# A change to a kernel

A Trainium2 kernel in raw Bass. Each change is traced through the code before it is run; then its result is given, and at the end why.

## The inputs

From the reference program:

~~~python
kernel_name = 'mk_perceiver_d1_seqx_r2_0c1513'
~~~

The reference program's inputs, by name, type and shape:

~~~text
x: float32 [16, 64, 512]
ctx_1024: float32 [16, 512, 512]
L0_xattn_Wq: float32 [512, 512]
L0_xattn_bq: float32 [512]
L0_xattn_Wk: float32 [512, 512]
L0_xattn_bk: float32 [512]
L0_xattn_Wv: float32 [512, 512]
L0_xattn_bv: float32 [512]
L0_xattn_Wo: float32 [512, 512]
L0_xattn_bo: float32 [512]
L0_attn_Wqkvg: float32 [2048, 512]
L0_attn_bqkvg: float32 [2048]
L0_attn_wave_frequency: float32 [16]
L0_attn_wave_damping: float32 [16]
L0_attn_wave_phase: float32 [16]
L0_attn_field_coupling: float32 [16, 16]
L0_attn_Wout: float32 [512, 512]
L0_attn_bout: float32 [512]
L0_ffn_W1: float32 [2048, 512]
L0_ffn_b1: float32 [2048]
L0_ffn_W2: float32 [512, 2048]
L0_ffn_b2: float32 [512]
~~~

## The kernel

This version passes the check below. Parts that the changes do not touch are left out, as marked.

~~~python
from contextlib import ExitStack
from concourse import bass, mybir
F32 = mybir.dt.float32
F32R = mybir.dt.float32r
I8 = mybir.dt.int8
ALU = mybir.AluOpType
ACT = mybir.ActivationFunctionType
AX = mybir.AxisListType
P = 128
B, T, D = 16, 64, 512
S = 512
SC = S // P
H = 16
HD = D // H
E8 = 8
G = 1024
FF = 2048
NT = B * T // P
DC = D // P
FC = FF // P
# ... lines 21 to 30 left out
NC = G // P
CT = NC + 1
def perceiver_kernel(nc, x, ctx, wq, wk, wv, woT, bo, wgT, bg, freq, damp, phase, coup, woutT, bout, w1T, w2T, b2,
                     small, out):
    st = ExitStack()
    with st:
        def sb(name, shape, dt=F32):
            return st.enter_context(nc.sbuf_tensor(name, shape, dt))
        def sem(name):
            return st.enter_context(nc.semaphore(name))
# ... lines 41 to 59 left out
        def f(ap):
            return ap.bitcast(F32)
# ... lines 62 to 69 left out
        lag_lo = sb("lag_lo", [P, T], F32R)
        lag_none = sb("lag_none", [P, T])
        rnorm = sb("rnorm", [P, H])
        mix_hi = sb("mix_hi", [P, P], F32R)
        mix_lo = sb("mix_lo", [P, P], F32R)
# ... lines 75 to 81 stand in the diff
        ln_ve = sb("ln_ve", [P, 3 * NT])
        ln_rs = sb("ln_rs", [P, 3 * NT])
        ln_nb = sb("ln_nb", [P, 3 * NT])
        neg_half = sb("neg_half", [P, 1])
        half_pi = sb("half_pi", [P, 1])
        b1c = sb("b1c", [P, FC])
        bqg = sb("bqg", [P, 2, DC])
# ... lines 89 to 97 left out
        wabs = sb("wabs", [P, 8])
        winv = sb("winv", [P, 4])
        (ctxr,), (wgraw,), (qfT, conv), (wst,) = region(
            [("ctxr", [P, 4, SC, D], F32)],
# ... lines 102 to 113 stand in the diff
             ("wv_hi", [P, DC, D], F32R), ("wv_lo", [P, DC, D], F32R)],
            [("toe_hi", [P, H, P], F32R), ("toe_lo", [P, H, P], F32R), ("woutraw", [P, DC, D], F32),
             ("bias_o", [P, D], F32)],
            [("wave_hi", [P, DC, B * T], F32R), ("wave_lo", [P, DC, B * T], F32R)])
        (m1_hi, m1_lo), (mt_hi, mt_lo), (wgq_hi, wgq_lo), (wout_hi, wout_lo) = region(
            [("m1_hi", [P, DC, D], F32R), ("m1_lo", [P, DC, D], F32R)],
            [("mt_hi", [P, 4, S], F32R), ("mt_lo", [P, 4, S], F32R)],
            [("wgq_hi", [P, DC, D], F32R), ("wgq_lo", [P, DC, D], F32R)],
            [("wout_hi", [P, DC, D], F32R), ("wout_lo", [P, DC, D], F32R)])
        (wkraw, wqraw), (qT,), (wgg_hi, wgg_lo) = region(
            [("wkraw", [P, DC, D], F32), ("wqraw", [P, DC, D], F32)],
            [("qT", [P, DC, B * T], F32)],
            [("wgg_hi", [P, DC, D], F32R), ("wgg_lo", [P, DC, D], F32R)])
        ((wvo_hi, wvo_lo, s_t, work, prob, at, amsb, amt_hi, amt_lo, qs),
         (k_raw, v_raw),
         (dep_hi, dep_lo, bkb, bvb),
# ... lines 130 to 136 stand in the diff
            [("dep_hi", [P, NT, D], F32R), ("dep_lo", [P, NT, D], F32R),
             ("bkb", [P, D], F32), ("bvb", [P, D], F32)],
            [("cvt_hi", [P, 2, D], F32R), ("cvt_lo", [P, 2, D], F32R), ("gate", [P, 2, D], F32),
             ("bias_2", [P, D], F32), ("w1s", [P, 2, DC, P], F32R), ("w2s", [P, 2, D], F32R),
             ("g32", [P, 2, D], F32), ("g_hi", [P, 2, D], F32R), ("g_lo", [P, 2, D], F32R)],
# ... lines 142 to 153 stand in the diff
        consts, par_in, tpos_ok = sem("consts"), sem("par_in"), sem("tpos_ok")
        ln_stats, ln_var, ln_rstd, ln_ready, xn_turned, xt_hi_ok, xt_lo_ok = map(sem, (
            "ln_stats", "ln_var", "ln_rstd", "ln_ready", "xn_turned", "xt_hi_ok", "xt_lo_ok"))
        m1_ps, m1_hi_ok, m1_lo_ok, wvo_ps, wvo_hi_ok, wvo_lo_ok = map(sem, (
            "m1_ps", "m1_hi_ok", "m1_lo_ok", "wvo_ps", "wvo_hi_ok", "wvo_lo_ok"))
        sums_ok, sumq_ok, qbias_ps, qbias_ok, u_ps, ctok_sum, ctok_ok, xbias_ps, xbias_ok, xres_ok = map(sem, (
            "sums_ok", "sumq_ok", "qbias_ps", "qbias_ok", "u_ps", "ctok_sum", "ctok_ok", "xbias_ps", "xbias_ok",
            "xres_ok"))
        abs_ok, abssum_ps, scale_ok, scaled_ok, tern_ok = map(sem, (
            "abs_ok", "abssum_ps", "scale_ok", "scaled_ok", "tern_ok"))
        q_ps, q_ok = sem("q_ps"), sem("q_ok")
        sp_u, lag_put, arg_ok, cos_ok, dec_ok, kern_ok, norm_ps, norm_ok = map(sem, (
# ... lines 166 to 177 stand in the diff
            "k_ps", "v_ps", "kb_ok", "kact_ok", "kfeat_ok", "vb_ok", "dep_ok", "dep_hi_ok", "dep_lo_ok"))
        wq_ps, qact_ok, qf_ok, wg_ps, gate_ok, qg_ok = map(sem, (
            "wq_ps", "qact_ok", "qf_ok", "wg_ps", "gate_ok", "qg_ok"))
        conv_odd_ok = sem("conv_odd_ok")
        toe_zero, toe_in, lag_ok, conv_ps, conv_ok, conv_turned, cvt_hi_ok, cvt_lo_ok, mixed, wave_ok, \
            wave_hi_ok, wave_lo_ok = map(sem, (
                "toe_zero", "toe_in", "lag_ok", "conv_ps", "conv_ok", "conv_turned", "cvt_hi_ok", "cvt_lo_ok",
                "mixed", "wave_ok", "wave_hi_ok", "wave_lo_ok"))
        wout_hi_ok, wout_lo_ok, bout_ok, out_ps, x2_ok, b2_ok = map(sem, (
            "wout_hi_ok", "wout_lo_ok", "bout_ok", "out_ps", "x2_ok", "b2_ok"))
        w1s_ok, w2s_ok, up_ps, gelu_ok, g_hi_ok, g_lo_ok, down_used, last_down, final_ok = map(sem, (
# ... lines 189 to 191 left out
        def rows(w):
            return w.rearrange("(c p) n -> p c n", p=P)
        def dep_view(buf, h):
            return buf[:, :, :].rearrange("p n (c h e) -> p n c h e", c=DC, h=H)[:, :, :, h, :]
        def token(t):
            return slice(t * P, t * P + P)
# ... lines 198 to 202 left out
            return n % DC, n // DC
        def q_bank(n):
# ... lines 205 to 210 stand in the diff
        def w_place(k, at):
            return at if k < 4 else at.rearrange("p (c n) -> p c n", c=4)
# ... lines 213 to 222 left out
        def ln2_xn(t):
            return xn[:, t % 2 if t >= 4 else 0, :]
        def piece(n):
            return n % DC, half(n // DC)
# ... lines 227 to 233 stand in the diff
        block = st.enter_context(nc.Block())
        @block.sync
        def _(sp):
            def first_loads(o):
                sp.dma_start(wqraw[:, o, :], rows(wq)[:, o, :]).then_inc(wqk_in[o], 16)
                sp.dma_start(wkraw[:, o, :], rows(wk)[:, o, :]).then_inc(wqk_in[o], 16)
                if o == 0:
                    sp.dma_start(cols[:, :, :], small[0]).then_inc(small_in, 16)
                    for n, a in enumerate((freq, damp, phase)):
                        sp.dma_start(wpar[:, n, :], a.partition_broadcast(P)).then_inc(par_in, 16)
                    sp.dma_start(cpl[0:H, :], coup).then_inc(par_in, 16)
                sp.dma_start(resid[:, 2 * o:2 * o + 2, :], x_v[:, 2 * o:2 * o + 2, :]).then_inc(x_in[o], 16)
            def abs_load(k):
                if k >= 3:
                    sp.wait_ge(abs_ok, k - 2)
                sp.dma_start(w_place(k, wab[:, k % 3, :]), w_chunk(k)).then_inc(wab_in[k % 3], 16)
            def ternary_load(k):
                sp.dma_start(w_place(k, wst[:, k % 4, :]), w_chunk(k)).then_inc(wst_in[k % 4], 16)
            for o in range(DC):
                first_loads(o)
            for k in range(3):
                abs_load(k)
# ... lines 256 to 274 stand in the diff
                    for m, part in enumerate((lag_hi, lag_lo)):
# ... lines 276 to 283 stand in the diff
            sp.dma_start(bvb[:, :], bg[1].partition_broadcast(P)).then_inc(kvb_in, 16)
            for k in range(2 * DC):
                if k < 4:
                    sp.wait_ge(wg_lo_ok[w_slot(k)], DC)
                else:
                    sp.wait_ge(tern_ok, k - 3)
                ternary_load(k)
            sp.wait_ge(v_ps, NT)
            sp.wait_ge(lag_put, 64)
# ... lines 293 to 306 left out
        def _(pool):
            steps = [0]
            def link(ins):
                steps[0] += 1
                ins.then_inc(pool_step, 1)
                pool.wait_ge(pool_step, steps[0])
            link(pool.memset(ident[:, :], 0.0))
            pool.affine_select(out=ident[:, :], in_=ident[:, :], compare_op=ALU.not_equal, fill=1.0, base=0,
                               pattern=[[-1, P]], channel_multiplier=1).then_inc(consts, 1)
            pool.memset(neg_half[:, :], -0.5).then_inc(consts, 1)
# ... lines 317 to 324 stand in the diff
            pool.wait_ge(tpos_ok, 2)
            pool.iota(tpos[:, NC:CT], pattern=[[1, 1]], base=T - 1, channel_multiplier=-1,
# ... lines 327 to 330 left out
            pool.tensor_scalar(tpos[:, :], tpos[:, :], 0.0, None, ALU.max).then_inc(tpos_ok, 1)
# ... lines 332 to 344 left out
            def attn_bias(t):
                if 0 <= t < NT:
                    pool.wait_ge(xbias_ok, 1)
                    pool.wait_ge(ln_ready, t + 1)
                    pool.tensor_tensor(resid[:, t, :], resid[:, t, :], xn[:, 1, :], ALU.add).then_inc(xres_ok, 1)
            def split_q(pair, b):
                if 0 <= pair < NT:
                    if pair:
                        pool.wait_ge(mt_used, 2 * DC * (pair - 1) + DC * (b + 1))
                    pool.wait_ge(q_ok, DC if pair < NT // 2 else 2 * DC)
                    src = qT[:, :, (2 * pair + b) * T:(2 * pair + b + 1) * T]
                    hi = qs[:, :, b, b * T:b * T + T]
                    lo = qs[:, :, b, (1 - b) * T:(1 - b) * T + T]
# ... lines 358 to 379 stand in the diff
            pool.wait_ge(k_ps, NT)
            pool.wait_ge(v_ps, NT)
            for m, buf in enumerate((toe_hi, toe_lo)):
                for q in range(2):
                    if m or q:
                        pool.wait_ge(toe_zero, 2 * m + q)
                    pool.memset(f(buf[q * T:q * T + T, :, q * T:q * T + T]), 0.0).then_inc(toe_zero, 1)
            pool.wait_ge(toe_zero, 4)
            pool.wait_ge(bout_in, 16)
            for t in range(NT):
                pool.tensor_tensor(resid[:, t, :], resid[:, t, :], bias_o[:, :], ALU.add).then_inc(bout_ok, 1)
# ... lines 391 to 416 left out
        def _(act):
# ... lines 418 to 466 left out
            abs_part(3)
            q_part(3)
# ... lines 469 to 475 stand in the diff
            abs_part(5)
            q_part(5)
# ... lines 478 to 480 left out
            def split_hi(n, hi, a, b):
                act.wait_ge(wg_in[n], 16)
                act.activation(hi[:, a:b, :], wgraw[:, w_slot(n), a:b, :], ACT.Copy).then_inc(wg_hi_ok[n], b - a)
            for i in range(NT + 1):
                def mt_hi_part(j):
                    g = 2 * DC * i + j
                    if i < NT:
                        act.wait_ge(ctx_turned, g + 1)
# ... lines 489 to 514 stand in the diff
                        if p:
                            act.wait_ge(exp_ok, p)
                            act.wait_ge(topk, 8 * p - 6)
                        to = slice(par * T, par * T + T)
                        act.activation(s_t[to, :], bank[2 + par][(1 - par) * T:(2 - par) * T, :],
                                       ACT.Copy).then_inc(cross_ok, 1)
                def keep_exp(p):
                    if 0 <= p < NT:
                        act.wait_ge(nmax_ok, p + 1)
# ... lines 524 to 539 stand in the diff
                            act.wait_ge(att_ps, p - (p == NT - 1))
# ... lines 541 to 559 stand in the diff
                if i == 2:
                    wvo_hi_part(3)
# ... lines 562 to 564 left out
                p = i - 4
                if 0 <= p < 4:
# ... lines 567 to 610 stand in the diff
            ln2_apply(7)
            xt_part(NT + 6, 6, ln2_bank(6))
            xt_part(NT + 7, 7, ln2_bank(7))
            def scale_part(k):
# ... lines 615 to 617 left out
                act.activation(v, v, ACT.Copy, scale=winv[:, 2 + k // 4:3 + k // 4]).then_inc(scaled_ok, 1)
            for t in range(NT):
# ... lines 620 to 624 left out
                act.activation(xn[:, t % 2, :], k_raw[:, t, :], ACT.Exp).then_inc(kact_ok, 1)
# ... lines 626 to 628 left out
                act.wait_ge(dep_ok, t + 1)
# ... lines 630 to 636 stand in the diff
                act.activation(qfT[:, c, tokens], bank[4 + n % 4][:, :], ACT.Relu, bias=bqg[:, 0, c:c + 1],
# ... lines 638 to 694 left out
        def _(dve):
# ... lines 696 to 771 left out
            for part in (PI_HI, PI_MID, PI_LO):
                link(dve.scalar_tensor_tensor(out=targ[:, :, :], in0=turns[:, :, :], scalar=-part,
                                              in1=targ[:, :, :], op0=ALU.mult, op1=ALU.add))
            absolute(targ[:, :, :], targ[:, :, :]).then_inc(arg_ok, 1)
            dve.wait_ge(cexp_ok, 1)
            link(dve.reciprocal(rinv[0:H, 0:1], rsum[0:H, :]))
# ... lines 778 to 784 stand in the diff
                dve.wait_ge(u_ps, 1)
# ... lines 786 to 789 left out
            def xbias_sum():
                dve.wait_ge(wo_in, 16)
# ... lines 792 to 854 left out
            def split_lo(n, lo, hi):
                for c in range(DC):
                    dve.wait_ge(wg_hi_ok[n], c + 1)
                    dve.tensor_tensor(lo[:, c, :], wgraw[:, w_slot(n), c, :], f(hi[:, c, :]),
                                      ALU.subtract).then_inc(wg_lo_ok[n], 1)
            def add_att(p):
                dve.wait_ge(xres_ok, p + 1)
                dve.wait_ge(att_ps, p + 1)
                dve.wait_ge(rinv_ok, p + 1)
                dve.scalar_tensor_tensor(out=resid[:, p, :], in0=att_bank(p)[:, :], scalar=rinv[:, p:p + 1],
                                         in1=resid[:, p, :], op0=ALU.mult, op1=ALU.add).then_inc(x1_ok, 1)
# ... lines 866 to 868 left out
            for i in range(NT + 1):
# ... lines 870 to 875 left out
                def top8(p, k):
                    if 0 <= p < NT:
# ... lines 878 to 884 left out
                        dve.match_replace(work[:, :], mx8[:, k, :], src[:, :], GONE).then_inc(topk, 1)
                def sum_rows(p, par):
                    if 0 <= p < NT:
                        rows64 = slice(par * T, par * T + T)
                        dve.wait_ge(cross_ok, 2 * p + 1 + par)
# ... lines 890 to 900 stand in the diff
                        dve.tensor_tensor(amt_part(p, 1), bank[7][:, :], f(amt_part(p, 0)),
                                          ALU.subtract).then_inc(amt_lo_ok, 1)
                mt_lo_part(0)
                if i == 1:
# ... lines 905 to 912 stand in the diff
                sum_rows(i - 1, 1)
                mt_lo_part(2)
                if 0 <= i - 1 < NT:
                    dve.wait_ge(scores_ok, 2 * i)
# ... lines 917 to 939 left out
                if i >= 3:
                    add_att(i - 3)
                p = i - 1
                if 0 <= p < NT:
                    dve.wait_ge(kept_ok, p + 1)
# ... lines 945 to 965 stand in the diff
            dve.wait_ge(att_ps, NT)
            def deposit(t):
                dve.wait_ge(dep_hi_ok, t + 1)
                dve.tensor_tensor(dep_lo[:, t, :], xn[:, t % 2, :], f(dep_hi[:, t, :]),
                                  ALU.subtract).then_inc(dep_lo_ok, 1)
            for t in range(NT):
                feat = xn[:, t % 2, :]
                dve.wait_ge(k_ps, t + 1)
                dve.tensor_tensor(k_raw[:, t, :], bank[2 * (t % 2)][:, :], bkb[:, :], ALU.add).then_inc(kb_ok, 1)
# ... lines 975 to 1063 left out
        def _(pe):
# ... lines 1065 to 1068 left out
            def turn(to, tile):
                for c in range(DC):
                    ins = pe.transpose(to[:, token(c)], tile[:, token(c)], ident[:, :])
                return ins
            def m1_step(o):
                pe.wait_ge(wqk_in[o], 32)
                for e in range(DC):
                    ins = pe.matmul(bank[e][:, :], wqraw[:, o, token(e)], wkraw[:, o, :], start=(o == 0),
                                    stop=(o == DC - 1))
                    if o == DC - 1:
                        ins.then_inc(m1_ps, 1)
            def turn_first(t):
                pe.wait_ge(ln_ready, t + 1)
                if t >= 4:
                    pe.wait_ge(xt_lo_ok, t - 1)
# ... lines 1084 to 1090 stand in the diff
            pe.wait_ge(sums_ok, DC)
            pe.wait_ge(xt_lo_ok, 1)
            for e in range(DC):
                pe.matmul(bank[4][:, e:e + 1], sum_k[:, token(e)], ones[:, :], start=True, stop=True)
            pe.matmul(bank[4][:, DC:DC + 1], bqk1[:, :].to_broadcast([P, P]), ones[:, :], start=True,
                      stop=True).then_inc(qbias_ps, 1)
            def q_product(n):
# ... lines 1098 to 1102 left out
                for e in range(DC):
                    if n == 0:
                        pe.wait_ge(m1_lo_ok, e + 1)
                    ins = three(q_bank(n)[:, :], m1_hi[:, e, token(d)], m1_lo[:, e, token(d)], xt_hi[:, e, half(h)],
# ... lines 1107 to 1140 left out
            def wvo_step(d, vs):
# ... lines 1142 to 1151 left out
                for v in vs:
                    ins = pe.matmul(wvo_bank(d)[:, :], wvraw[:, v, token(d)], woraw[:, v, :], start=(v == 0),
# ... lines 1154 to 1176 left out
            def k_product(t):
# ... lines 1178 to 1182 left out
                for d in range(DC):
                    if t == 0:
                        pe.wait_ge(wg_lo_ok[0], d + 1)
                    ins = three(bank[2 * (t % 2)][:, :], xt_hi[:, d, token(t)], xt_lo[:, d, token(t)], wk_hi[:, d, :],
                                wk_lo[:, d, :], d == 0, d == DC - 1)
                ins.then_inc(k_ps, 1)
            def v_product(t):
                if t >= 2:
                    pe.wait_ge(vb_ok, t - 1)
                if t == 0:
                    pe.wait_ge(x1_ok, NT - 1)
                for d in range(DC):
                    if t == 0:
                        pe.wait_ge(wg_lo_ok[1], d + 1)
                    ins = three(bank[2 * (t % 2) + 1][:, :], xt_hi[:, d, token(t)], xt_lo[:, d, token(t)],
                                wv_hi[:, d, :], wv_lo[:, d, :], d == 0, d == DC - 1)
                ins.then_inc(v_ps, 1)
            for i in range(NT + 1):
                def chunk(j):
# ... lines 1202 to 1208 stand in the diff
                        if g >= 4:
                            pe.wait_ge(mt_lo_ok, g - 3 if early else g - 1)
# ... lines 1211 to 1217 stand in the diff
                        pair, par, d = g // (2 * DC), g // DC % 2, g % DC
                        pe.wait_ge(mt_lo_ok, g + 1)
                        if d == 0:
                            pe.wait_ge(qs_ok, 4 * pair + 2 * par + 2)
                            if g == 0:
                                pe.wait_ge(q_ok, 2 * DC)
                            if pair:
                                pe.wait_ge(scores_ok, 2 * pair - 1 + par)
# ... lines 1226 to 1259 stand in the diff
                            pe.wait_ge(amt_lo_ok, pair + 1)
                            if pair == NT - 2:
                                pe.wait_ge(mt_lo_ok, 2 * DC * NT)
                            elif pair:
                                pe.wait_ge(x1_ok, min(pair, NT - 2))
                        for d in steps:
                            ins = three(att_bank(pair)[:, :], amt_part(pair, 0)[:, token(d)],
                                        amt_part(pair, 1)[:, token(d)], wvo_hi[:, d, :], wvo_lo[:, d, :], d == 0,
                                        d == DC - 1)
                        if steps[-1] == DC - 1:
                            ins.then_inc(att_ps, 1)
                def turn_prob(pair):
                    if 0 <= pair < NT:
                        pe.wait_ge(kept_ok, pair + 1)
# ... lines 1274 to 1280 stand in the diff
                g0 = 2 * DC * i
                ahead = 3 if i < 2 else 2
# ... lines 1283 to 1289 left out
                if i == 2:
                    turn_prob(0)
# ... lines 1292 to 1305 stand in the diff
                    continue
# ... lines 1307 to 1353 stand in the diff
            project(7, (0, 1, 2, 3))
            k_product(1)
# ... lines 1356 to 1364 left out
            def features(to, hi, lo, n):
                c, tokens = piece(n)
                for d in range(DC):
                    ins = three(to, hi[:, d, token(c)], lo[:, d, token(c)], xt_hi[:, d, tokens], xt_lo[:, d, tokens],
# ... lines 1369 to 1383 left out
            def wave_out(t):
# ... lines 1385 to 1391 left out
                for c in range(DC):
                    ins = three(bank[4 + t % 2][:, :], wave_hi[:, c, token(t)], wave_lo[:, c, token(t)],
# ... lines 1394 to 1404 left out
            for n in range(2 * DC + 1):
                if n < 2 * DC:
# ... lines 1407 to 1415 left out
                    for k in range(4):
                        ins = pe.transpose(bank[n % 2][:, token(k)], conv[:, 4 * h + k, token(c)], ident[:, :])
# ... lines 1418 to 1431 left out
            def down(n):
# ... lines 1433 to 1438 left out
                for k in range(4):
# ... lines 1440 to 1444 left out
                    ins = pe.matmul(to, g_hi[:, n % 2, token(k)], w2s[:, n % 2, :], start=False, stop=(c == FC - 1))
# ... lines 1446 to 1449 left out
            for n in range(2 * FC + 1):
                if n < 2 * FC:
# ... lines 1452 to 1455 left out
                    for d in range(DC):
                        pe.matmul(bank[n % 2][:, :], w1s[:, n % 2, d, :], xt_lo[:, d, half(n // FC)], start=(d == 0),
                                  stop=False)
                        ins = pe.matmul(bank[n % 2][:, :], w1s[:, n % 2, d, :], xt_hi[:, d, half(n // FC)],
# ... lines 1460 to 1465 left out
def kernel(x, ctx_1024, L0_xattn_Wq, L0_xattn_bq, L0_xattn_Wk, L0_xattn_bk, L0_xattn_Wv, L0_xattn_bv, L0_xattn_Wo,
# ... lines 1467 to 1494 left out
    ins = {}
    for name, v in arrays.items():
        arrays[name] = v = np.ascontiguousarray(v)
        ins[name] = nc.dram_tensor(name, v.shape, mybir.dt.from_np(v.dtype), kind="ExternalInput").ap()
    out = nc.dram_tensor("out", (B, T, D), F32, kind="ExternalOutput").ap()
    small = [ins.pop(n) for n in ("attn_bias_cols", "b1_cols", "wave_bias_cols")]
    perceiver_kernel(nc, small=small, out=out, **ins)
    r = run_bass_kernel_spmd(nc, [arrays], core_ids=[0])
    return r.results[0]["out"]
~~~

## The check

Each version is built for the chip and then run in the instruction-level simulator with its race detector on. The run must end, and the outputs must be finite and agree with the reference within bounds. A version can fail by a data race, a semaphore race, a deadlock, NaN or inf, wrong values, a read of memory that it has not written, or a refusal by the build. The simulator fills memory that was never written with NaN and refuses most reads of bytes that still belong to an earlier tile.

## Change 1, to the kernel above

~~~diff
--- before.py
+++ after.py
@@ -75,7 +75,6 @@
         ident = sb("ident", [P, P])
         ones = sb("ones", [P, 1])
         mask8 = sb("mask8", [P, E8])
-        fold = sb("fold", [P, T])
         xn = sb("xn", [P, 2, D])
         ln_s = sb("ln_s", [P, 3 * NT, 6])
         ln_mv = sb("ln_mv", [P, 3 * NT, 2])
@@ -102,12 +101,11 @@
             [("wgraw", [P, 4, DC, D], F32)],
             [("qfT", [P, DC, B * T], F32), ("conv", [P, NT, D], F32)],
             [("wst", [P, 4, FF], F32)])
-        (nat_hi, nat_lo), \
-            (early_hi, xn4, early_lo, xn2, targ, tdec, habs, cpr, wpar, wtmp, cpl, tpos), \
+        (ctx2,), \
+            (xn6, targ, tdec, habs, cpr, wpar, wtmp, cpl, tpos), \
             (wk_hi, wk_lo, wv_hi, wv_lo), (toe_hi, toe_lo, woutraw, bias_o), (wave_hi, wave_lo) = region(
-            [("nat_hi", [P, 2, SC, D], F32R), ("nat_lo", [P, 2, SC, D], F32R)],
-            [("early_hi", [P, SC, D], F32), ("xn4", [P, 4, D], F32), ("early_lo", [P, SC, D], F32),
-             ("xn2", [P, 2, D], F32), ("targ", [P, H, CT], F32), ("tdec", [P, H, CT], F32), ("habs", [P, H, NC], F32),
+            [("ctx2", [P, 4, SC, D], F32)],
+            [("xn6", [P, NT - 2, D], F32), ("targ", [P, H, CT], F32), ("tdec", [P, H, CT], F32), ("habs", [P, H, NC], F32),
              ("cpr", [P, P], F32), ("wpar", [P, 3, H], F32), ("wtmp", [P, 6, H], F32), ("cpl", [P, H], F32),
              ("tpos", [P, CT], F32)],
             [("wk_hi", [P, DC, D], F32R), ("wk_lo", [P, DC, D], F32R),
@@ -130,7 +128,7 @@
          (cvt_hi, cvt_lo, gate, bias_2, w1s, w2s, g32, g_hi, g_lo),
          (wab, turns, sum_k, sum_q, bias_x)) = region(
             [("wvo_hi", [P, DC, D], F32R), ("wvo_lo", [P, DC, D], F32R),
-             ("s_t", [P, S], F32), ("work", [P, S], F32), ("prob", [P, S], F32), ("at", [P, 2, SC, P], F32R),
+             ("s_t", [P, S], F32), ("work", [P, S], F32), ("prob", [P, S], F32), ("at", [P, 2, SC, T], F32),
              ("amsb", [P, D], F32), ("amt_hi", [P, D], F32R), ("amt_lo", [P, D], F32R),
              ("qs", [P, DC, 2, P], F32R)],
             [("k_raw", [P, NT, D], F32), ("v_raw", [P, NT, D], F32)],
@@ -142,12 +140,12 @@
             [("wab", [P, 3, FF], F32), ("turns", [P, H, CT], F32), ("sum_k", [P, D], F32), ("sum_q", [P, D], F32),
              ("bias_x", [P, D], F32)])
         bank = [st.enter_context(nc.psum_tensor(f"bank{n}", [P, 512], F32)) for n in range(8)]
-        small_in, tab_in, bo_in, wo_in, wv_in = map(sem, ("small_in", "tab_in", "bo_in", "wo_in", "wv_in"))
+        small_in, bo_in, wo_in, wv_in = map(sem, ("small_in", "bo_in", "wo_in", "wv_in"))
         wst_in = [sem(f"wst_in{n}") for n in range(4)]
         wab_in = [sem(f"wab_in{n}") for n in range(3)]
         wqk_in = [sem(f"wqk_in{n}") for n in range(DC)]
         x_in = [sem(f"x_in{n}") for n in range(4)]
-        ctx_in = [sem(f"ctx_in{n}") for n in range(4)]
+        ctx_in = [sem(f"ctx_in{n}") for n in range(8)]
         kvb_in, wout_in, bout_in, b2_in, stored = map(sem, ("kvb_in", "wout_in", "bout_in", "b2_in", "stored"))
         wg_in = [sem(f"wg_in{n}") for n in range(4)]
         pool_step, dve_step = sem("pool_step"), sem("dve_step")
@@ -166,12 +164,11 @@
             "sp_u", "lag_put", "arg_ok", "cos_ok", "dec_ok", "kern_ok", "norm_ps", "norm_ok"))
         cmax_ok, cexp_ok, cpr_ok, coup_ps, mix_ok = map(sem, ("cmax_ok", "cexp_ok", "cpr_ok", "coup_ps", "mix_ok"))
         ctx_turned, mt_hi_ok, mt_lo_ok, mt_used = map(sem, ("ctx_turned", "mt_hi_ok", "mt_lo_ok", "mt_used"))
-        nat_hi_ok, nat_lo_ok, qs_ok, cross_ok, scores_ok = map(sem, (
-            "nat_hi_ok", "nat_lo_ok", "qs_ok", "cross_ok", "scores_ok"))
+        qs_ok, cross_ok, scores_ok = map(sem, ("qs_ok", "cross_ok", "scores_ok"))
         topk, nmax_ok, exp_ok, kept_ok, rinv_ok = map(sem, (
             "topk", "nmax_ok", "exp_ok", "kept_ok", "rinv_ok"))
-        prob_turned, at_hi_ok, at_lo_ok, am_ps, am_ok, amt_ps, amt_hi_ok, amt_lo_ok, att_ps, x1_ok = map(sem, (
-            "prob_turned", "at_hi_ok", "at_lo_ok", "am_ps", "am_ok", "amt_ps", "amt_hi_ok", "amt_lo_ok",
+        prob_turned, at_ok, am_ps, am_ok, amt_ps, amt_hi_ok, amt_lo_ok, att_ps, x1_ok = map(sem, (
+            "prob_turned", "at_ok", "am_ps", "am_ok", "amt_ps", "amt_hi_ok", "amt_lo_ok",
             "att_ps", "x1_ok"))
         wg_hi_ok, wg_lo_ok = ([sem(f"wg_{part}_ok{n}") for n in range(4)] for part in ("hi", "lo"))
         k_ps, v_ps, kb_ok, kact_ok, kfeat_ok, vb_ok, dep_ok, dep_hi_ok, dep_lo_ok = map(sem, (
@@ -205,6 +202,8 @@
             return bank[n % 4]
         def ctx_bank(g):
             return bank[(6, 7, 0, 1)[g % 4]] if g < 4 * DC else bank[g % 2]
+        def ctx_tile(b):
+            return (ctxr if b % 8 < 4 else ctx2)[:, b % 4, :, :]
         def w_chunk(k):
             q = k % 4
             return rows(w1T)[:, q, :] if k < 4 else rows(w2T)[:, 4 * q:4 * q + 4, :]
@@ -227,7 +226,7 @@
         def down_bank(t):
             return 4 + t if t < 4 else t - 2
         def first_xn(t):
-            return xn4[:, t, :] if t < 4 else xn2[:, t - 4, :] if t < 6 else xn[:, t - 6, :]
+            return xn6[:, t, :] if t < NT - 2 else xn[:, t - NT + 2, :]
         lags = nc.dram_tensor("lags", (2, H, 2 * T), F32, kind="Internal").ap()
         def wvo_bank(d):
             return bank[4 + d % 2]
@@ -256,19 +255,21 @@
             sp.dma_start(woraw[:, :, :], rows(woT)).then_inc(wo_in, 16)
             sp.dma_start(bias_x[:, :], bo.partition_broadcast(P)).then_inc(bo_in, 16)
             for b in range(B):
-                for c in range(SC):
-                    if b >= 4:
-                        sp.wait_ge(ctx_turned, DC * (b - 3))
-                        sp.wait_ge(nat_lo_ok, SC * (b - 4) + c + 1)
-                    sp.dma_start(ctxr[:, b % 4, c, :], rows(ctx[b])[:, c, :]).then_inc(ctx_in[b % 4], 16)
+                if b == 4:
+                    sp.wait_ge(ctok_ok, 1)
+                    sp.wait_ge(mix_ok, 1)
+                    sp.wait_ge(norm_ok, 1)
+                if b >= 8:
+                    sp.wait_ge(am_ps, b // 2 - 3)
+                sp.dma_start(ctx_tile(b), rows(ctx[b])).then_inc(ctx_in[b % 8], 16)
                 if b == 1:
                     for k in range(3, 2 * DC):
                         if k == 2 * DC - 2:
                             sp.dma_start(wvraw[:, :, :], rows(wv)).then_inc(wv_in, 16)
                         abs_load(k)
                 if b == 3:
-                    sp.dma_start(b1c[:, :], small[1]).then_inc(tab_in, 16)
-                    sp.dma_start(bqg[:, :, :], small[2]).then_inc(tab_in, 16)
+                    sp.dma_start(b1c[:, :], small[1]).then_inc(small_in, 16)
+                    sp.dma_start(bqg[:, :, :], small[2]).then_inc(small_in, 16)
                 if b == 4:
                     sp.wait_ge(lag_ok, 2)
                     sp.wait_ge(tpos_ok, 5)
@@ -276,8 +277,7 @@
                         sp.dma_start(lags[m, :, T:2 * T], lag_none[0:H, :]).then_inc(lag_put, 16)
                         sp.dma_start(lags[m, :, 0:T], f(part[0:H, :])).then_inc(lag_put, 16)
             for s, n in enumerate((2, 3, 0, 1)):
-                sp.wait_ge(ctx_turned, DC * (B - 3 + s))
-                sp.wait_ge(nat_lo_ok, SC * (B - 3 + s))
+                sp.wait_ge(am_ps, 5 + s // 2)
                 sp.dma_start(wgraw[:, s, :, :], rows(wgT[n])).then_inc(wg_in[n], 16)
             sp.wait_ge(att_ps, NT - 1)
             sp.dma_start(bkb[:, :], bg[0].partition_broadcast(P)).then_inc(kvb_in, 16)
@@ -317,8 +317,6 @@
             pool.memset(half_pi[:, :], TWO_PI / 4).then_inc(consts, 1)
             pool.memset(ones[:, :], 1.0).then_inc(consts, 1)
             pool.wait_ge(consts, 4)
-            pool.tensor_tensor(fold[:, :], ident[:, 0:T], ident[:, T:P], ALU.add).then_inc(consts, 1)
-            pool.wait_ge(consts, 5)
             pool.memset(lag_none[:, :], 0.0).then_inc(tpos_ok, 1)
             pool.iota(tpos[:, 0:NC], pattern=[[P, NC]], base=0, channel_multiplier=1,
                       allow_small_or_imprecise_dtypes=True).then_inc(tpos_ok, 1)
@@ -358,22 +356,12 @@
                     pool.tensor_scalar(hi, src, 1.0, 0.0, ALU.mult, ALU.add).then_inc(qs_ok, 1)
                     pool.wait_ge(qs_ok, 4 * pair + 2 * b + 1)
                     pool.tensor_tensor(lo, src, f(hi), ALU.subtract).then_inc(qs_ok, 1)
-            def nat_lo_part(pair, par):
-                if 0 <= pair < NT:
-                    b = 2 * pair + par
-                    for c in range(SC):
-                        pool.wait_ge(nat_hi_ok, SC * b + c + 1)
-                        pool.tensor_tensor(nat_lo[:, par, c, :], ctxr[:, b % 4, c, :], f(nat_hi[:, par, c, :]),
-                                           ALU.subtract).then_inc(nat_lo_ok, 1)
             split_q(0, 0)
             for i in range(NT + 1):
                 split_q(i, 1)
                 if 0 <= i - 4 < 4:
                     rstd(NT + i - 4)
-                if i != 1:
-                    nat_lo_part(max(i - 1, 0), 0)
                 split_q(i + 1, 0)
-                nat_lo_part(i - 1, 1)
                 attn_bias(i - 1)
             for t in range(4, NT):
                 rstd(NT + t)
@@ -469,7 +457,7 @@
             act.wait_ge(dec_ok, 1)
             act.activation(tdec[:, :, :], tdec[:, :, :], ACT.Exp, scale=-1.0).then_inc(cos_ok, 1)
             act.wait_ge(arg_ok, 1)
-            act.wait_ge(consts, 5)
+            act.wait_ge(consts, 4)
             act.activation(targ[:, :, :], targ[:, :, :], ACT.Sin, bias=half_pi[:, :], scale=-1.0).then_inc(cos_ok, 1)
             abs_part(4)
             q_part(4)
@@ -489,26 +477,12 @@
                         if g >= 4:
                             act.wait_ge(mt_used, g - 3)
                         act.activation(mt_hi[:, g % 4, :], ctx_bank(g)[:, :], ACT.Copy).then_inc(mt_hi_ok, 1)
-                def am_part(pair, par):
+                def am_part(pair):
                     if 0 <= pair < NT:
-                        b = 2 * pair + par
-                        act.wait_ge(am_ps, b + 1)
-                        if b:
-                            act.wait_ge(amt_ps, b)
-                        act.activation(amsb[:, :], bank[4 + par][:, :], ACT.Copy).then_inc(am_ok, 1)
-                def nat_hi_part(pair, par, cs):
-                    if 0 <= pair < NT:
-                        b = 2 * pair + par
-                        if cs[0] == 0:
-                            act.wait_ge(ctx_in[b % 4], 64 * (b // 4 + 1))
-                            if b >= 2:
-                                act.wait_ge(am_ps, b - 1)
-                            elif b == 1:
-                                act.wait_ge(ctok_ok, 1)
-                                act.wait_ge(mix_ok, 1)
-                                act.wait_ge(norm_ok, 1)
-                        for c in cs:
-                            act.activation(nat_hi[:, par, c, :], ctxr[:, b % 4, c, :], ACT.Copy).then_inc(nat_hi_ok, 1)
+                        act.wait_ge(am_ps, pair + 1)
+                        if pair:
+                            act.wait_ge(amt_ps, pair)
+                        act.activation(amsb[:, :], bank[5][:, :], ACT.Copy).then_inc(am_ok, 1)
                 def cross(p, par):
                     if 0 <= p < NT:
                         act.wait_ge(mt_used, 2 * DC * p + DC * (par + 1))
@@ -524,16 +498,16 @@
                         if p:
                             act.wait_ge(prob_turned, p)
                         act.activation(prob[:, :], s_t[:, :], ACT.Exp, bias=nmax[:, :], scale=SCALE).then_inc(exp_ok, 1)
-                def at_hi_part(p):
+                def at_part(p):
                     if 0 <= p < NT:
                         act.wait_ge(prob_turned, p + 1)
                         if p:
-                            act.wait_ge(am_ps, 2 * p)
-                        act.activation(at[:, :, :, 0:T], bank[4][:, :].rearrange("p (c b n) -> p b c n", c=SC, b=2),
-                                       ACT.Copy).then_inc(at_hi_ok, 1)
+                            act.wait_ge(am_ps, p)
+                        act.activation(at[:, :, :, :], bank[4][:, :].rearrange("p (c b n) -> p b c n", c=SC, b=2),
+                                       ACT.Copy).then_inc(at_ok, 1)
                 def amt_hi_part(p):
                     if 0 <= p < NT:
-                        act.wait_ge(amt_ps, 2 * p + 2)
+                        act.wait_ge(amt_ps, p + 1)
                         if p == NT - 2:
                             act.wait_ge(mt_used, 2 * DC * NT)
                         elif p:
@@ -541,19 +515,14 @@
                         act.activation(amt_part(p, 0), bank[7][:, :], ACT.Copy).then_inc(amt_hi_ok, 1)
                 if i == NT:
                     cross(NT - 1, 1)
-                    nat_hi_part(NT - 1, 0, (0, 1))
-                    am_part(NT - 2, 0)
-                    nat_hi_part(NT - 1, 0, (2, 3))
-                    am_part(NT - 2, 1)
+                    am_part(NT - 2)
                     keep_exp(NT - 1)
                     amt_hi_part(NT - 2)
-                    nat_hi_part(NT - 1, 1, (0, 1))
-                    nat_hi_part(NT - 1, 1, (2, 3))
                     continue
                 mt_hi_part(0)
                 if i in (1, 2):
                     wvo_hi_part(2 * i - 2)
-                at_hi_part(i - 2)
+                at_part(i - 2)
                 mt_hi_part(1)
                 cross(i - 1, 1)
                 mt_hi_part(2)
@@ -567,44 +536,36 @@
                     if p:
                         act.wait_ge(xn_turned, NT + p)
                     ln_apply(NT + p, p, xn[:, 0, :])
-                if i != 1:
-                    nat_hi_part(max(i - 1, 0), 0, (0, 1))
                 keep_exp(i - 1)
                 mt_hi_part(4)
-                am_part(i - 2, 0)
-                if i != 1:
-                    nat_hi_part(max(i - 1, 0), 0, (2, 3))
+                am_part(i - 2)
                 mt_hi_part(5)
                 if i == 1:
                     wvo_hi_part(1)
-                nat_hi_part(i - 1, 1, (0, 1))
                 mt_hi_part(6)
-                am_part(i - 2, 1)
                 p = i - 4
                 if 0 <= p < 4:
                     xt_part(NT + p, p, bank[4])
                 mt_hi_part(7)
-                nat_hi_part(i - 1, 1, (2, 3))
                 amt_hi_part(i - 2)
                 if i == NT - 1:
-                    at_hi_part(NT - 2)
+                    at_part(NT - 2)
                 cross(i, 0)
             def ln2_apply(t):
                 act.wait_ge(xn_turned, NT + (4 if t < 6 else t - 1))
                 ln_apply(NT + t, t, ln2_xn(t))
-            at_hi_part(NT - 1)
-            act.wait_ge(mt_used, 4 * B)
-            split_hi(2, wgq_hi, 0, DC)
-            am_part(NT - 1, 0)
+            at_part(NT - 1)
             split_hi(0, wk_hi, 0, DC // 2)
-            am_part(NT - 1, 1)
             split_hi(0, wk_hi, DC // 2, DC)
+            am_part(NT - 1)
             amt_hi_part(NT - 1)
             ln2_apply(4)
             ln2_apply(5)
             split_hi(1, wv_hi, 0, DC)
             xt_part(NT + 4, 4, ln2_bank(4))
             xt_part(NT + 5, 5, ln2_bank(5))
+            act.wait_ge(mt_used, 4 * B)
+            split_hi(2, wgq_hi, 0, DC)
             ln2_apply(6)
             act.wait_ge(qs_ok, 4 * NT)
             split_hi(3, wgg_hi, 0, DC)
@@ -630,7 +591,7 @@
                 act.activation(dep_hi[:, t, :], xn[:, t % 2, :], ACT.Copy).then_inc(dep_hi_ok, 1)
             act.wait_ge(wg_lo_ok[2], DC)
             act.wait_ge(wg_lo_ok[3], DC)
-            act.wait_ge(tab_in, 32)
+            act.wait_ge(small_in, 48)
             for n in range(2 * DC):
                 c, tokens = piece(n)
                 act.wait_ge(wq_ps, n + 1)
@@ -778,7 +739,7 @@
             link(dve.tensor_scalar(cpl[0:H, :], cpl[0:H, :], rinv[0:H, 0:1], None, ALU.mult))
             dve.tensor_copy(cpr[0:H, :].rearrange("p (h e) -> p h e", e=E8),
                             cpl[0:H, :].unsqueeze(2).to_broadcast([H, H, E8])).then_inc(cpr_ok, 1)
-            dve.wait_ge(consts, 5)
+            dve.wait_ge(consts, 4)
             dve.tensor_reduce(mask8[:, :], ident[:, :].rearrange("p (h e) -> p e h", e=E8), AX.X,
                               ALU.add).then_inc(cpr_ok, 1)
             def token_part(t):
@@ -890,11 +851,6 @@
                         dve.scalar_tensor_tensor(out=s_t[rows64, :], in0=bank[2 + par][rows64, :],
                                                  scalar=ctok[rows64, p:p + 1], in1=s_t[rows64, :], op0=ALU.add,
                                                  op1=ALU.add).then_inc(scores_ok, 1)
-                def at_lo_part(p):
-                    if 0 <= p < NT:
-                        dve.wait_ge(at_hi_ok, p + 1)
-                        dve.tensor_tensor(at[:, :, :, T:P], bank[4][:, :].rearrange("p (c b n) -> p b c n", c=SC, b=2),
-                                          f(at[:, :, :, 0:T]), ALU.subtract).then_inc(at_lo_ok, 1)
                 def amt_lo_part(p):
                     if 0 <= p < NT:
                         dve.wait_ge(amt_hi_ok, p + 1)
@@ -905,8 +861,6 @@
                     scales()
                 if i in (1, 2):
                     wvo_lo_part(2 * i - 2)
-                if i < NT:
-                    at_lo_part(i - 2)
                 mt_lo_part(1)
                 if 0 <= i - 4 < 4:
                     ln2_stats(i - 4)
@@ -945,21 +899,19 @@
                     dve.reciprocal(rinv[:, p:p + 1], rsum[:, :]).then_inc(rinv_ok, 1)
                 if i < NT:
                     amt_lo_part(i - 2)
-                if i == NT - 1:
-                    at_lo_part(NT - 2)
                 sum_rows(i, 0)
-            at_lo_part(NT - 1)
             ln2_stats(4)
             ln2_stats(5)
-            split_lo(2, wgq_lo, wgq_hi)
-            dve.wait_ge(am_ps, B)
+            dve.wait_ge(am_ps, NT - 1)
             split_lo(0, wk_lo, wk_hi)
+            add_att(6)
             amt_lo_part(NT - 1)
-            add_att(6)
             ln2_stats(6)
             xt_lo_part(NT + 4, 4, ln2_bank(4))
             xt_lo_part(NT + 5, 5, ln2_bank(5))
+            dve.wait_ge(am_ps, NT)
             split_lo(1, wv_lo, wv_hi)
+            split_lo(2, wgq_lo, wgq_hi)
             add_att(7)
             ln2_stats(7)
             dve.wait_ge(kvb_in, 32)
@@ -1084,7 +1036,7 @@
                 turn(turn_bank(t), first_xn(t)).then_inc(xn_turned, 1)
             for o in range(DC - 1):
                 m1_step(o)
-            pe.wait_ge(consts, 5)
+            pe.wait_ge(consts, 4)
             for t in range(4):
                 turn_first(t)
             m1_step(DC - 1)
@@ -1202,7 +1154,7 @@
                     if i < NT:
                         b, d, g = 2 * i + j // DC, j % DC, 2 * DC * i + j
                         if d == 0:
-                            pe.wait_ge(ctx_in[b % 4], 64 * (b // 4 + 1))
+                            pe.wait_ge(ctx_in[b % 8], 16 * (b // 8 + 1))
                         early = g < 4 * DC
                         if g < 2:
                             pe.wait_ge(xbias_ok if g else mix_ok, 1)
@@ -1211,7 +1163,7 @@
                         elif g >= 2:
                             pe.wait_ge(q_ok, g + 3)
                         for c in range(SC):
-                            ins = pe.transpose(ctx_bank(g)[:, token(c)], ctxr[:, b % 4, c, token(d)], ident[:, :])
+                            ins = pe.transpose(ctx_bank(g)[:, token(c)], ctx_tile(b)[:, c, token(d)], ident[:, :])
                         ins.then_inc(ctx_turned, 1)
                 def score(g):
                     if 0 <= g < 2 * DC * NT:
@@ -1226,34 +1178,26 @@
                         pe.matmul(bank[2 + par][:, :], qs[:, d, par, :], mt_lo[:, g % 4, :], start=(d == 0), stop=False)
                         pe.matmul(bank[2 + par][:, :], qs[:, d, par, :], mt_hi[:, g % 4, :], start=False,
                                   stop=(d == DC - 1)).then_inc(mt_used, 1)
-                def weigh(pair, par, part):
+                def weigh(pair, cs):
                     if 0 <= pair < NT:
-                        b = 2 * pair + par
-                        if part == 0:
-                            pe.wait_ge(at_lo_ok, pair + 1)
-                            if b == 1:
+                        if cs[0] == 0:
+                            pe.wait_ge(at_ok, pair + 1)
+                            if pair == 0:
                                 pe.wait_ge(wvo_lo_ok, DC)
-                            if b >= 2:
-                                pe.wait_ge(am_ok, b - 1)
-                        pe.wait_ge(nat_lo_ok, SC * b + 2 * part + 2)
-                        for c in (2 * part, 2 * part + 1):
-                            pe.matmul(bank[4 + par][:, :], at[:, par, c, :], nat_lo[:, par, c, :], start=(c == 0),
-                                      stop=False)
-                            ins = pe.matmul(bank[4 + par][:, :], at[:, par, c, :], nat_hi[:, par, c, :], start=False,
-                                            stop=(c == SC - 1))
-                        if part:
+                            else:
+                                pe.wait_ge(am_ok, pair)
+                        for c in cs:
+                            for par in range(2):
+                                ins = pe.matmul(bank[5][par * T:par * T + T, :], at[:, par, c, :],
+                                                ctx_tile(2 * pair + par)[:, c, :], start=(c == 0), stop=(c == SC - 1))
+                        if cs[-1] == SC - 1:
                             ins.then_inc(am_ps, 1)
-                def join(pair, par):
+                def join(pair):
                     if 0 <= pair < NT:
-                        b = 2 * pair + par
-                        pe.wait_ge(am_ok, b + 1)
-                        if par == 0 and pair:
+                        pe.wait_ge(am_ok, pair + 1)
+                        if pair:
                             pe.wait_ge(amt_lo_ok, pair)
-                        for d in range(DC):
-                            at0 = d * P + T * par
-                            ins = pe.matmul(bank[7][:, at0:at0 + T], amsb[:, token(d)], fold[:, :], start=True,
-                                            stop=True)
-                        ins.then_inc(amt_ps, 1)
+                        turn(bank[7], amsb).then_inc(amt_ps, 1)
                 def project(pair, steps):
                     if 0 <= pair < NT:
                         if steps[0] == 0:
@@ -1274,7 +1218,7 @@
                         if pair == 0:
                             pe.wait_ge(wvo_lo_ok, 3)
                         if pair >= 1:
-                            pe.wait_ge(am_ok, 2 * pair - 1)
+                            pe.wait_ge(at_ok, pair)
                         if pair >= 3:
                             pe.wait_ge(xt_lo_ok, NT + min(pair - 2, 4))
                         turn(bank[4], prob).then_inc(prob_turned, 1)
@@ -1292,14 +1236,9 @@
                 wvo_in_turn(i, 1)
                 project(i - 3, (0,))
                 if i == NT:
-                    weigh(i - 2, 0, 0)
-                    weigh(i - 2, 0, 1)
-                    weigh(i - 2, 1, 0)
-                    weigh(i - 2, 1, 1)
-                    project(i - 3, (1,))
-                    join(i - 2, 0)
-                    join(i - 2, 1)
-                    project(i - 3, (2, 3))
+                    weigh(i - 2, (0, 1, 2, 3))
+                    project(i - 3, (1, 2, 3))
+                    join(i - 2)
                     project(i - 2, (0, 1))
                     turn_prob(i - 1)
                     project(i - 2, (2, 3))
@@ -1307,47 +1246,44 @@
                 chunk(2)
                 score(g0 + 2 - ahead)
                 wvo_in_turn(i, 2)
-                weigh(i - 2, 0, 0)
+                weigh(i - 2, (0, 1))
                 chunk(3)
                 score(g0 + 3 - ahead)
                 wvo_in_turn(i, 3)
-                weigh(i - 2, 0, 1)
+                weigh(i - 2, (2, 3))
                 chunk(4)
                 score(g0 + 4 - ahead)
                 wvo_in_turn(i, 4)
-                weigh(i - 2, 1, 0)
                 project(i - 3, (1,))
                 chunk(5)
                 score(g0 + 5 - ahead)
                 wvo_in_turn(i, 5)
-                weigh(i - 2, 1, 1)
-                join(i - 2, 0)
+                project(i - 3, (2,))
                 if 0 <= i - 4 < 4:
                     pe.wait_ge(ln_ready, NT + i - 4 + 1)
-                    pe.wait_ge(am_ok, 2 * (i - 2) + 1)
+                    pe.wait_ge(at_ok, i - 1)
                     turn(bank[4], xn[:, 0, :]).then_inc(xn_turned, 1)
                 chunk(6)
                 score(g0 + 6 - ahead)
                 wvo_in_turn(i, 6)
-                project(i - 3, (2, 3))
+                project(i - 3, (3,))
                 chunk(7)
                 score(g0 + 7 - ahead)
                 wvo_in_turn(i, 7)
-                join(i - 2, 1)
+                join(i - 2)
                 if i != 1:
                     turn_prob(i - 1)
             def ln2_turn(t):
                 pe.wait_ge(ln_ready, NT + t + 1)
-                if t < 6:
-                    pe.wait_ge(am_ok, B - 5 + t)
+                if t == 4:
+                    pe.wait_ge(at_ok, NT)
+                elif t == 5:
+                    pe.wait_ge(am_ok, NT)
                 else:
                     pe.wait_ge(xt_lo_ok, NT + t - 1)
                 turn(ln2_bank(t), ln2_xn(t)).then_inc(xn_turned, 1)
-            for par in range(2):
-                weigh(7, par, 0)
-                weigh(7, par, 1)
-            join(7, 0)
-            join(7, 1)
+            weigh(7, (0, 1, 2, 3))
+            join(7)
             k_product(0)
             ln2_turn(4)
             ln2_turn(5)
~~~

### Trace

1. The diff, in order.
   - `fold` goes.
   - `nat_hi`/`nat_lo` become `ctx2`; `early_*`, `xn4`, `xn2` become `xn6`.
   - `at` shrinks to `[P, 2, SC, T]` F32.
   - `tab_in` merges into `small_in`; `ctx_in` gets 8 entries; the nat and `at_hi/lo` semaphores go, `at_ok` comes.
   - `ctx_tile` and `first_xn` are new or altered.
   - SP: one DMA per `b`, with waits on `ctok_ok`, `mix_ok`, `norm_ok` and `am_ps`; the `wgraw` waits change.
   - Pool: `fold` and `nat_lo_part` go.
   - ACT: `am_part(pair)`, `at_part`, a tail reorder. DVE: `at_lo_part` goes, a tail reorder.
   - PE: `weigh` in fp32 to two halves of bank 5, `join` by `turn`, new bank-4 waits.

2. Constants. `affine_select`, `neg_half`, `half_pi` and `ones` each add 1, so `consts` reaches 4. ACT, DVE, PE and pool now wait for 4. Closed.

3. Context slots. b=0..3 use `ctxr`, b=4..7 `ctx2`, b=8 `ctxr` slot 0 again. b=8 waits `am_ps` 8//2-3=1 (pair 0), b=10 waits 2, b=15 waits 4 (pair 3 held b=7). PE waits 16 for the first use and 32 for the second. The transposes of a pair are issued on PE before its `weigh`, and the Trainium skill's TensorE page states that matmuls complete in program order. `wgraw` slots 0 and 1 hold b=8 and 9, so `am_ps` 5 is right; slots 2 and 3 need 6, as written. Closed.

4. `wk_*` and `wv_*` over `ctx2`, each piece 8 KiB. `wk_hi` covers b=12 and follows `at_part(7)`, which waits `am_ps` 7. `wk_lo` covers b=13 and DVE waits `am_ps` 7. `wv_hi` covers b=14 after `am_part(7)` waits 8; `wv_lo` covers b=15 after DVE waits `NT`. Closed.

5. Is `weigh` legal and right? Each matmul has K=128, M=64, N=512, fp32 on both sides. Outputs are bank 5 partitions 0–63 and 64–127. `start=(c == 0)` clears quadrants 0–1 for par 0 and 2–3 for par 1; the PSUM page makes the zero region bank × quadrants, so the interleaved groups do not disturb each other. `amsb` rows are par*64+t, and `turn(bank[7], amsb)` puts them at columns d*128+64*par+t, the layout the old `join` wrote. Closed.

6. Bank 4. `turn_prob(pair)` waits `at_ok` pair, so the earlier `at_part` has read the bank. The LN turn at iteration i waits `at_ok` i-1, which covers `at_part(i-2)`; `turn_prob(i-1)` then waits `xt_lo_ok` NT+i-3, which covers LN tile i-4 for these trips. Bank 5: `weigh` waits `am_ok` pair, and `ln2_turn(5)` waits `am_ok` 8. Closed as far as printed.

7. Cycles. At i=2 PE turns pair 0, ACT does `at_part(0)`, PE does both halves of `weigh(0)` before chunk 4, then ACT does `am_part(0)` after `mt_hi_part(4)`. At i=5 the same order serves pair 3. At i=8 `weigh(6)` needs `at_ok` 7, set at the end of ACT's i=7; `join(6)` needs `am_ok` 7, which comes before `keep_exp(7)`. In the tail, `weigh(7)`, `join(7)`, `k_product(0)` depend on ACT and DVE work that is issued ahead of anything needing them. No cycle appears.

8. `small_in`: can a wait for 16 be met by the table DMAs? They are issued after `abs_load(7)` waits `abs_ok` 5, i.e. after `abs_part(4)`, which ACT issues after `q_part(3)`. The waiters for `cols` are left out. The final wait of 48 needs all three transfers. Nothing printed breaks it.

9. `ctx2`, loaded from b=4 on, over `xn6`, `targ`, `tdec` and the rest. SP now carries the waits `ctok_ok`, `mix_ok`, `norm_ok` that ACT's removed `nat_hi_part` carried. Several readers of that area are left out, so some residual risk stays.

10. Shrinking `at` moves every later name of its overlay variant. The `region` body is left out; packing each list in order is the natural reading of its use. Old offsets in bytes: `wvo_hi/lo` 0–16384, `s_t` to 18432, `work` to 20480, `prob` to 22528, `at` to 26624, `amsb` to 28672, `amt_hi` to 30720, `amt_lo` to 32768, `qs` 32768–36864. New: `at` ends at 24576, `amsb` 26624, `amt_hi` 28672, `amt_lo` 30720, and `qs` is 30720–34816.

11. The variant alive at the same time as early `qs` is `wab, turns, sum_k, sum_q, bias_x`. `wab` is 3*2048*4 = 24576. CT=9, so `turns` is 16*9*4=576 and ends at 25152. `sum_k` ends at 27200, `sum_q` at 29248, and `bias_x` is 29248–31296. Before the change `qs` began 1472 bytes beyond `bias_x`. Now bytes 30720–31296, which are `bias_x` columns 368–511, are the first 576 bytes of `qs`: all of `qs[:, 0, 0, :]` and 16 columns of `qs[:, 0, 1, :]`.

12. Does anything order them? Pool runs `split_q(0, 0)` before its loop. For pair 0 it skips `mt_used` and waits only `pool.wait_ge(q_ok, DC if pair < NT // 2 else 2 * DC)`, thus 4, then writes `hi` into `qs[:, :, 0, 0:64]` and `lo` into 64:128. `bias_x` is loaded by SP under `bo_in`, and its consumer is the xbias work on DVE, ending in `xbias_ok`. Pool's printed wait on `xbias_ok` is in `attn_bias`, after `split_q(0, 0)` in the stream. PE's wait on `xbias_ok` is at chunk g=1, and does not gate the first four q products. The exact `bias_x` read and the waits inside `q_part` are left out, but the printed `q_ok` gate names nothing of xbias. A read of `bias_x` unordered with the write of `qs` follows; if the write lands first, 144 columns of the output bias are also wrong.

13. Other moved names. `amsb` now covers `turns` and part of `sum_k`, and `amt_*` covers `sum_*`, but they are first written at i=2, long after those sums are consumed. `dep_lo` over `qs` and the `bkb` load come after the scores. These look late enough.

14. Weighing. Slots, counts and numerics close. The fault with printed byte evidence is `qs` sliding onto `bias_x` with only `q_ok` before the first write; it is met early, ahead of the context loop. The forecast is a data race in SBUF, with the left-out packing and xbias order as the remaining doubt.

Verdict before the run: it fails with a data race (chance of passing: 27 in 100).

### Result

The version failed with a data race.

~~~text
RaceCondition: Single-core race (core 0)
READ(bias_x) without proper synchronization with prior op WRITE(qs) which is Pool instruction #33, but this READ is only synchronized with Pool instructions through #32.
Prior Instruction I-229 :  PL TensorScalarPtr wait:S[q_ok]>=4 out=[dt.float32r@qs_set:[[1024, 128], [256, 4], [1, 64]]] in=[dt.float32@qT_set:[[4096, 128], [1024, 4], [1, 64]], 1, 0] op0=AluOpType.mult reverse0=False op1=AluOpType.add reverse1=False apply_transpose=False is_tensor_scalar_addr=False is_scalar_tensor_tensor=False is_tensor_tensor_scan=False negate_second_output=False  update:S[qs_ok]++1
Current Instruction I-1585 : DVE TensorTensor wait:S[ctok_sum]>=2 out=[dt.float32@xn_set+512:[[1024, 128], [1, 512]]] in=[dt.float32@bias_x_set:[[512, 128], [1, 512]], dt.float32@bank7_set:[[512, 128], [1, 512]]] op=AluOpType.add  update:S[xbias_ok]++1
~~~

## Trying a fix

Steps 10 to 12 found it: Pool's `q_ok` >= 4 write I-229 hits `qs`, which the smaller `at` slid onto `bias_x`; DVE's I-1585 reads it only at `ctok_sum` >= 2. `qs` must regain byte 32768; padding also restores `amsb`, `amt_hi` and `amt_lo`, unlike another Pool wait.

~~~diff
--- before.py
+++ after.py
@@ -123,5 +123,5 @@
             [("qT", [P, DC, B * T], F32)],
             [("wgg_hi", [P, DC, D], F32R), ("wgg_lo", [P, DC, D], F32R)])
-        ((wvo_hi, wvo_lo, s_t, work, prob, at, amsb, amt_hi, amt_lo, qs),
+        ((wvo_hi, wvo_lo, s_t, work, prob, at, at_pad, amsb, amt_hi, amt_lo, qs),
          (k_raw, v_raw),
          (dep_hi, dep_lo, bkb, bvb),
@@ -130,5 +130,5 @@
             [("wvo_hi", [P, DC, D], F32R), ("wvo_lo", [P, DC, D], F32R),
              ("s_t", [P, S], F32), ("work", [P, S], F32), ("prob", [P, S], F32), ("at", [P, 2, SC, T], F32),
-             ("amsb", [P, D], F32), ("amt_hi", [P, D], F32R), ("amt_lo", [P, D], F32R),
+             ("at_pad", [P, D], F32), ("amsb", [P, D], F32), ("amt_hi", [P, D], F32R), ("amt_lo", [P, D], F32R),
              ("qs", [P, DC, 2, P], F32R)],
             [("k_raw", [P, NT, D], F32), ("v_raw", [P, NT, D], F32)],
~~~

The 2048-byte pad puts `qs` at 32768 to 36864, past `bias_x`, which ends at 31296. The variant with `dep_hi`, `dep_lo`, `bkb` and `bvb` already takes 36864 bytes, so the overlay need not grow. In-order packing by `region` is likely. The race ended the run early; the shared `small_in` count, or `weigh(0, (0, 1))` waiting for `wvo_lo_ok` before `chunk(3)`, could still hide a fault. Passing is more likely than not. Chance of passing: 77 in 100.

The patched version deadlocked.

~~~text
DeadlockException: Deadlock detected!
simulate(): machine quiescent with 51 timeline(s) still parked — deadlock:
  core 0 I-105: parked on SemWait { wait: SyncWait { sync_type: semaphore, id: 198, ant_name: Some("am_ps"), wait_mode: sem_ge_imm, wait_value: Some(1), wait_reg: None }, receive_overhead_ns: 0 }
  core 0 I-1708: parked on SemWait { wait: SyncWait { sync_type: semaphore, id: 185, ant_name: Some("mt_hi_ok"), wait_mode: sem_ge_imm, wait_value: Some(20), wait_reg: None }, receive_overhead_ns: 7 }
  core 0 I-1710: parked on DeviceAcquire { device: Engine { engine: DVE, component: WAIT_STAGE }, role: OTHER, parts: DeviceParts { mask: 65535, mode: 0 } }
  core 0 I-1712: parked on DeviceAcquire { device: Engine { engine: DVE, component: WAIT_STAGE }, role: OTHER, parts: DeviceParts { mask: 65535, mode: 0 } }
[cut]
~~~

### A second try, on top of the first

The pad cured the reported race; a deadlock it hid now shows. SP's I-105 waits for `am_ps` 1, the end of `weigh(0)`. I-1708 waits for `mt_hi_ok` 20, likely `mt_lo_part(3)` at i=2; the message is cut before PE. Count 20 needs ACT's `mt_hi_part(3)`, so PE's `chunk(3)`. The change issues `weigh(0, (0, 1))` before `chunk(3)`, and its first call waits `wvo_lo_ok` DC; the fourth `wvo_lo` step likely stands behind I-1708 in DVE's queue. Formerly only b == 1 waited for that, after `chunk(4)` and `wvo_in_turn(i, 4)`. The wait itself must stay, because `wvo_bank` uses bank 5. Pair 0 has to be weighed at that later place, the only printed one the old order shows to be late enough.

~~~diff
--- before.py
+++ after.py
@@ -1247,12 +1247,16 @@
                 score(g0 + 2 - ahead)
                 wvo_in_turn(i, 2)
-                weigh(i - 2, (0, 1))
+                if i != 2:
+                    weigh(i - 2, (0, 1))
                 chunk(3)
                 score(g0 + 3 - ahead)
                 wvo_in_turn(i, 3)
-                weigh(i - 2, (2, 3))
+                if i != 2:
+                    weigh(i - 2, (2, 3))
                 chunk(4)
                 score(g0 + 4 - ahead)
                 wvo_in_turn(i, 4)
+                if i == 2:
+                    weigh(0, (0, 1, 2, 3))
                 project(i - 3, (1,))
                 chunk(5)
~~~

PE now issues `chunk(3)` and `chunk(4)` before it waits for `wvo_lo_ok`, which frees `mt_hi_part(3)` and DVE. ACT reaches `am_part(0)` after `mt_hi_part(4)`, whose transposes are issued, and `weigh(0)` still precedes `chunk(5)`. Semaphore totals and the order of pairs stay the same. What remains is the left-out DVE order around the `wvo_lo` step, and a race later in the loop or in the reordered tail that neither run reached. Chance of passing: 77 in 100.

The patched version passed the check.

The run confirms both repairs together: the pad cures the race and the later `weigh(0)` breaks the deadlock; the patched version was not run on a chip. The pad gives back the 2048 bytes saved in `at`, and pair 0's weighing no longer sits around `chunk(3)`. The DVE queue order behind I-1708 was inferred from left-out lines. "the only printed one" is too strong: the old order also shows the place after `chunk(5)` to be late enough. In the first try, "`qs` must regain byte 32768" is too strict as well: any start at or past byte 31296 clears `bias_x`.

## Why change 1 failed

Overlaid names that different engines access need a semaphore path between those accesses or disjoint bytes. The message shows the missing path, and before the change 1472 bytes between `bias_x` and `qs` protected these lines.

The deadlock has its own rule: an engine's stream must not wait for a count while the work that the count depends on needs something issued later in that same stream. The old `weigh` left PE free to issue `chunk(3)` and `chunk(4)` first, because its b == 0 half used bank 4 alone. Putting both halves of pair 0 on bank 5 moved the wait for `wvo_lo_ok` DC ahead of them. That the awaited DVE step stands behind one that needs `chunk(3)` rests on left-out lines; the passing run, with the wait kept and only its place changed, bears it out.

A chip would be exposed to the race too: the architecture page of the Trainium skill calls unsynchronised access by independent engines a real hazard, and the bias would take `qs` values if the write landed first (not run).

The trace in hindsight. The forecast was right, by the real cause of the race. Steps 10 to 12 decided it, and their offsets, the 576-byte overlap and the 1472-byte gap hold on recount.

Step 12, "144 columns", overstates the quoted `split_q(0, 0)`: its hi and lo halves cover 128 of them (368–495); the last 16 belong to `split_q(0, 1)`.

Step 13, "`amt_*` covers `sum_*`", is incomplete: `amt_lo` at 28672–30720 also covers `bias_x` from 29248.

Step 7, "No cycle appears", is refuted by the first try's run. It lists pair 0's `weigh` but never tests `pe.wait_ge(wvo_lo_ok, DC)`, which now comes before `chunk(3)`. The race had hidden that deadlock.

Steps 8, 9 and 12 rested partly on left-out lines. The race message settles the missing order between `qs` and `bias_x`. The patched version passed with the `small_in` and b=4 lines of steps 8 and 9 as they were, so the check found no fault there.

To carry over. When a buffer in an overlaid region changes size, recompute the byte offsets of every later name and check each new overlap with the other variants for a semaphore path between the accesses. When a wait moves earlier in an engine's stream, check that nothing it depends on needs work issued after it there.
